# A change to a kernel

A Trainium2 kernel in Tile. Each change is traced through the code before it is run; then its result is given, and at the end why.

## The inputs

The reference program's inputs, by name, type and shape:

~~~text
L0_attn_x: float32 [8, 512, 128]
L0_attn_time_maa_x: float32 [1, 1, 128]
L0_attn_time_maa: float32 [4, 1, 1, 128]
L0_attn_time_maa_w1: float32 [128, 128]
L0_attn_time_maa_w2: float32 [4, 128, 32]
L0_attn_time_decay: float32 [1, 1, 128]
L0_attn_time_decay_w1: float32 [64, 128]
L0_attn_time_decay_w2: float32 [128, 64]
L0_attn_time_aaaaa: float32 [1, 1, 128]
L0_attn_time_aaa_w1: float32 [16, 128]
L0_attn_time_aaa_w2: float32 [128, 16]
L0_attn_time_kkk_w1: float32 [16, 128]
L0_attn_time_kkk_w2: float32 [128, 16]
L0_attn_gate_w1: float32 [128, 128]
L0_attn_gate_w2: float32 [128, 128]
L0_attn_time_misc_a: float32 [1, 1, 128]
L0_attn_ma_w1: float32 [16, 128]
L0_attn_ma_w2: float32 [128, 16]
L0_attn_time_misc_k: float32 [1, 1, 128]
L0_attn_mk_w1: float32 [16, 128]
L0_attn_mk_w2: float32 [128, 16]
L0_attn_receptance: float32 [128, 128]
L0_attn_key_w: float32 [128, 128]
L0_attn_value: float32 [128, 128]
L0_attn_output: float32 [128, 128]
L0_attn_ln_w: float32 [128]
L0_attn_ln_b: float32 [128]
L0_attn_time_faaaa: float32 [128]
L0_ffn_Wr: float32 [48, 128]
L0_ffn_W1: float32 [48, 4, 128, 128]
L0_ffn_b1: float32 [48, 4, 128]
L0_ffn_W2: float32 [48, 4, 128, 32]
L0_ffn_b2: float32 [48, 4, 32]
L1_attn_Wq: float32 [256, 128]
L1_attn_Wk: float32 [256, 128]
L1_attn_Wv: float32 [128, 128]
L1_attn_Wo: float32 [128, 128]
L1_ffn_Wg: float32 [128, 8]
L1_ffn_W1: float32 [8, 128, 512]
L1_ffn_b1: float32 [8, 512]
L1_ffn_W2: float32 [8, 512, 128]
L1_ffn_b2: float32 [8, 128]
L2_attn_qkv_w: float32 [128, 384]
L2_attn_qkv_b: float32 [384]
L2_attn_out_w: float32 [128, 128]
L2_attn_out_b: float32 [128]
L2_attn_g_attn: float32 [128]
L2_attn_b_attn: float32 [128]
L2_attn_g1: float32 [128]
L2_attn_b1: float32 [128]
L2_attn_g2: float32 [128]
L2_attn_b2: float32 [128]
L2_attn_w_ctx: float32 [128, 128]
L2_attn_w_x: float32 [128, 128]
L2_attn_b_inl: float32 [128]
L2_attn_ff_w1: float32 [128, 512]
L2_attn_ff_b1: float32 [512]
L2_attn_ff_w2: float32 [512, 128]
L2_attn_ff_b2: float32 [128]
L2_ffn_w1_w: float32 [512, 128]
L2_ffn_w1_s: float32 [512]
L2_ffn_w2_w: float32 [512, 128]
L2_ffn_w2_s: float32 [512]
L2_ffn_h1_w: float32 [512, 512]
L2_ffn_h1_s: float32 [512]
L2_ffn_h2_w: float32 [512, 512]
L2_ffn_h2_s: float32 [512]
L2_ffn_w3_w: float32 [128, 512]
L2_ffn_w3_s: float32 [128]
L3_attn_W_in: float32 [128, 812]
L3_attn_W_out: float32 [256, 128]
L3_attn_dt_bias: float32 [4]
L3_attn_B_bias: float32 [4, 128]
L3_attn_C_bias: float32 [4, 128]
L3_attn_B_norm_w: float32 [128]
L3_attn_C_norm_w: float32 [128]
L3_attn_D: float32 [4]
L3_ffn_Wq: float32 [128, 128]
L3_ffn_Wk: float32 [128, 128]
L3_ffn_Wv: float32 [128, 128]
L3_ffn_Wo: float32 [128, 128]
L3_ffn_Wff: float32 [128, 128]
~~~

## The kernel

This version passes the check below. Parts that the changes do not touch are left out, as marked.

~~~python
from contextlib import ExitStack, contextmanager
from itertools import chain
import numpy as np
import concourse.bass as bass
import concourse.tile as tile
from concourse import mybir
from concourse.masks import make_identity
F32 = mybir.dt.float32
BF16 = mybir.dt.bfloat16
I32 = mybir.dt.int32
U32 = mybir.dt.uint32
AF = mybir.ActivationFunctionType
ALU = mybir.AluOpType
AX = mybir.AxisListType
PSUM = bass.MemoryType.PSUM
DRAM = bass.MemoryType.DRAM
P = 128
B = 8
T = 512
C = 128
N = B * T
NT = N // P
JT = T // P
H = 16
LAG = 2
# ... lines 26 to 31 left out
        self.parts, self.at, self.n = [], {}, 0
    def add(self, name, a, row=0):
        assert a.ndim == 2 and row + a.shape[0] <= P
        self.parts.append((a, row, self.n))
        self.at[name] = (row, a.shape[0], self.n, a.shape[1])
# ... lines 37 to 44 left out
        self.t, self.at = tile_, at
# ... lines 46 to 52 left out
def bc(ap, axis, n):
    a = ap.unsqueeze(axis)
    shape = list(a.shape)
    shape[axis] = n
    return a.to_broadcast(shape)
class Kern:
    def __init__(self, ctx, tc):
        self.ctx, self.tc, self.nc = ctx, tc, tc.nc
        nc = self.nc
        self.pers = ctx.enter_context(tc.tile_pool(name="pers", bufs=1))
        self.ps = None
        self.dram = ctx.enter_context(tc.tile_pool(name="dram", bufs=1, space=DRAM))
        self.ident = self.pers.tile([P, P], F32, name="ident")
# ... lines 66 to 70 left out
    def banks(self, name, **bufs):
        with self.tc.tile_pool(name=name, bufs=1, space=PSUM) as pool:
            old, self.ps = self.ps, (pool, bufs)
            yield
            self.ps = old
    def psum(self, tag, shape):
        pool, bufs = self.ps
        return pool.tile(list(shape), F32, tag=tag, name=tag, bufs=bufs[tag])
    def pa(self, shape=(P, 512)):
        return self.psum("pa", shape)
    def pf(self, shape=(P, 512)):
        return self.psum("pf", shape)
    def pu(self, n):
        return self.psum("pu", (P, n, 512))
    def evac(self, out, in_):
        self.n_evac += 1
        if self.n_evac % 2:
            self.nc.scalar.copy(out, in_)
        else:
            self.nc.vector.tensor_copy(out, in_)
# ... lines 91 to 98 left out
    def layernorm(self, pool, x, xn, eps, nt=NT, group=8):
        nc = self.nc
        s1 = pool.tile([P, nt], F32, name="ln_s1")
        ss = pool.tile([P, nt], F32, name="ln_ss")
        for g in range(0, nt, group):
            sl = slice(g, g + group)
            nc.vector.tensor_reduce(s1[:, sl], x[:, sl, :], AX.X, ALU.add)
            nc.vector.tensor_scalar(s1[:, sl], s1[:, sl], 1.0 / C, None, ALU.mult)
            nc.vector.tensor_tensor(xn[:, sl, :], x[:, sl, :], bc(s1[:, sl], 2, C), ALU.subtract)
            sq = pool.tile([P, group, C], F32, name="ln_sq")
            nc.scalar.activation(sq, xn[:, sl, :], AF.Square)
            nc.vector.tensor_reduce(ss[:, sl], sq, AX.X, ALU.add)
        std = pool.tile([P, nt], F32, name="ln_std")
        nc.scalar.activation(std, ss, AF.Sqrt, bias=eps, scale=1.0 / C)
        nc.vector.reciprocal(std, std)
        for g in range(0, nt, group):
            sl = slice(g, g + group)
            nc.vector.tensor_tensor(xn[:, sl, :], xn[:, sl, :], bc(std[:, sl], 2, C), ALU.mult)
    def to_features(self, src, dst, nt=NT, scale=None, bias=None):
        nc = self.nc
        for g in range(0, nt, 4):
            ps = self.psum("pa" if "pa" in self.ps[1] else "pf", (P, 4, P))
            for i in range(4):
                nc.tensor.transpose(ps[:, i, :], src[:, g + i, :], self.ident)
            out = dst[:, g * P : (g + 4) * P]
            flat = ps.rearrange("p a b -> p (a b)")
            if scale is not None:
                nc.vector.tensor_scalar(out, flat, scale, bias, ALU.mult, ALU.add)
            else:
                self.evac(out, flat)
# ... lines 129 to 151 left out
    def score(self, kT, qT, g, i0, n_heads, c0, m, q0, pu, stop=True):
# ... lines 153 to 157 left out
    def weigh(self, po, va, at_, i0, n_heads, q0, first, last):
        m = T - q0
        for i in range(n_heads):
            o = slice((i0 + i) * 32, (i0 + i) * 32 + 32)
            self.nc.tensor.matmul(
                po[o, q0:], va[:, i, :], at_[:, i, 0:m], start=first, stop=last
            )
    def normalize(self, pool, out, po, count=None, more=None):
        nc = self.nc
        oT = pool.tile([P, T], F32, name="oT_n")
        self.evac(oT, po)
        ps = self.pf((P, JT, P))
# ... lines 170 to 185 left out
        bufs = [pool.tile([P, JT, H, 32], F32, name=f"{name}{i}") for i in range(2)]
# ... lines 187 to 191 left out
    def project(self, pool, src, w, out, bias=None):
        nc = self.nc
        sT = pool.tile([P, JT * P], F32, name="proj_t")
        self.to_features(src, sT, nt=JT)
        ps = self.pf((P, JT, C))
# ... lines 197 to 221 left out
    one = np.zeros((P, 1), np.float32)
    one[96] = 1.0
# ... lines 224 to 234 left out
    one = np.zeros((64, 1), np.float32)
    one[48] = 1.0
# ... lines 237 to 256 left out
def layer0(k, x, A, at):
# ... lines 258 to 261 left out
    with ExitStack() as ctx:
# ... lines 263 to 266 left out
        xT = cp.tile([P, B, T + 1], F32, name="xT0")
# ... lines 268 to 371 left out
        with tc.tile_pool(name="l0a", bufs=2) as tp, tc.tile_pool(name="l0a1", bufs=1) as tp1:
            xn = tp1.tile([P, NT, C], F32, name="xn0")
# ... lines 374 to 429 left out
        ep = pool("l0e", 2)
        bp = pool("l0b", 1)
        up = pool("l0u", 2)
        def experts(ne=2):
# ... lines 434 to 465 left out
            def output(e):
                py = pys[e] = k.pf((P, 2, P))
# ... lines 468 to 472 left out
                yT = yTs[e] = ep.tile([P, P], F32, name="yT0")
                nc.scalar.activation(yT, py[:, 0, :], AF.Identity, bias=cn["b2"][:, e : e + 1])
            def add(e):
                py = pys.pop(e)
# ... lines 477 to 546 left out
        for jt in range(JT):
# ... lines 548 to 593 left out
            mu = bp.tile([P, P], F32, name="mu")
# ... lines 595 to 615 left out
            for b0 in range(0, B, 4):
                oT = oTs[:, b0 : b0 + 4, :]
# ... lines 618 to 625 left out
    with tc.tile_pool(name="l0z", bufs=2) as zp:
# ... lines 627 to 631 left out
def pack1(i):
# ... lines 633 to 638 left out
    one = np.zeros((4, 2, 16, 2), np.float32)
# ... lines 640 to 652 left out
def choose1(k, cn, xT, idx, gate):
    nc, tc = k.nc, k.tc
    M = E1 * NT
    with tc.tile_pool(name="ch", bufs=1) as pool, tc.tile_pool(name="ch2", bufs=2) as pool2:
        tl = lambda name, shape, dt=F32: pool.tile([P, *shape], dt, name=name)
        ps = k.pa((P, NT, E1))
# ... lines 659 to 698 left out
        ps = k.pa()
# ... lines 700 to 749 left out
            slots = pool2.tile([P, P], F32, name="slots")
# ... lines 751 to 757 left out
class Layer1:
    def __init__(self, k, cp, x, A, at):
# ... lines 760 to 764 left out
        self.xT = cp.tile([P, N], F32, name="xT1")
        self.s = cp.tile([P, NT, C], F32, name="s1")
        self.idx = cp.tile([P, E1, 8], I32, name="idx1")
        self.gate = cp.tile([P, E1, 8], F32, name="gate1")
        self.va2 = [cp.tile([P, JT, H * 9 + 23], F32, name=f"va1{i}") for i in range(2)]
# ... lines 770 to 772 left out
        with tc.tile_pool(name="l1a", bufs=2) as tp, tc.tile_pool(name="l1a1", bufs=1) as tp1:
            xn = tp1.tile([P, NT, C], F32, name="xn1")
# ... lines 775 to 783 left out
        self.qp, self.sp, self.yp = pool("l1q", 2), pool("l1s", LAG + 2), pool("l1y", 2)
# ... lines 785 to 787 left out
    def choice_and_experts(self):
# ... lines 789 to 791 left out
        with k.tc.tile_pool(name="l1w", bufs=2) as wp, k.tc.tile_pool(name="l1e", bufs=2) as ep:
            for e in range(E1):
# ... lines 794 to 814 left out
                for hf in range(2):
                    hT.append(ep.tile([P, 4, 512], F32, name="hT1"))
# ... lines 817 to 824 left out
                for hf in range(2):
                    po = k.pa((P, 4, C))
# ... lines 827 to 843 left out
    def begin(self, b):
        k, nc, cn, qp, xT = self.k, self.k.nc, self.cn, self.qp, self.xT
        q = self.q[b] = {}
        tk = slice(b * T, (b + 1) * T)
        q["qT"] = qp.tile([P, 4, T], F32, name="qT1")
        q["kT"] = qp.tile([P, 2, T], F32, name="kT1")
        for t in range(2):
            ts = slice(t * P, (t + 1) * P)
            ps = k.pa()
            nc.tensor.matmul(ps, cn["Wk"][:, ts], xT[:, tk], start=True, stop=True)
            k.evac(q["kT"][:, t, :], ps)
            yield
            ps = k.pa()
            nc.tensor.matmul(ps, cn["Wq"][:, ts], xT[:, tk], start=True, stop=True)
            for v in range(2):
                own = cn["own"][:, v : v + 1]
                if v:
                    nc.vector.tensor_scalar(q["qT"][:, 2 * t + v, :], ps, own, None, ALU.mult)
                else:
                    nc.scalar.activation(q["qT"][:, 2 * t + v, :], ps, AF.Copy, scale=own)
            yield
        V = qp.tile([P, JT, C], F32, name="V1", bufs=1)
        ps = k.pa((P, JT, C))
        for j in range(JT):
            t0 = (b * JT + j) * P
            nc.tensor.matmul(ps[:, j, :], xT[:, t0 : t0 + P], cn["Wv"], start=True, stop=True)
        nc.vector.tensor_copy(V, ps)
        nc.gpsimd.tensor_copy(
            self.by_head(self.va2[b % 2])[:, :, :, 0:8], V.rearrange("p j (h d) -> p j h d", d=8)
        )
        yield
        ps = k.pa((P, JT, C))
        nc.tensor.matmul(ps, k.half_causal, V, start=True, stop=False)
        for j in range(JT - 1):
            nc.tensor.matmul(
                ps[:, j + 1 :, :], k.half, bc(V[:, j, :], 1, JT - 1 - j), start=False, stop=(j == JT - 2)
            )
        q["hb"] = qp.tile([P, JT, C], F32, name="hb1")
        k.evac(q["hb"], ps)
        q["yb"] = self.yp.tile([P, JT, C], F32, name="yb1")
        yield
# ... lines 885 to 889 left out
        for i, pu in pairs:
# ... lines 891 to 896 left out
        for i, pu in pairs:
# ... lines 898 to 902 left out
    def sums(self, b, g, kc, at_):
        k, nc, q = self.k, self.k.nc, self.q[b]
        va = self.va2[b % 2]
        if kc == 0:
            q["po"] = k.pf()
        po = q["po"]
# ... lines 909 to 914 left out
        if kc == JT - 1:
            q["oT"] = self.yp.tile([P, T], F32, name="oT1")
            k.evac(q["oT"], po)
    def group(self, b, g):
        k, nc, cn, yp, q = self.k, self.k.nc, self.cn, self.yp, self.q[b]
        oT = q["oT"]
        ps = k.pa((P, JT, P))
# ... lines 922 to 924 left out
        of = lambda a: a.rearrange("p t (a i v d) -> p t a i v d", a=2, i=4, v=2)[:, :, g // 2, :, g % 2, :]
# ... lines 926 to 937 left out
        ps = k.pa((P, JT, C))
# ... lines 939 to 942 left out
def layer1(k, x, A, at):
    nc, tc = k.nc, k.tc
    with ExitStack() as ctx:
        ctx.enter_context(k.banks("l1p", pu=2, pf=1, pa=3))
        pool = lambda name, bufs=1: ctx.enter_context(tc.tile_pool(name=name, bufs=bufs))
        L = Layer1(k, pool("l1c"), x, A, at)
        work = ExitStack()
        L.pools(lambda name, bufs: work.enter_context(tc.tile_pool(name=name, bufs=bufs)))
        work.enter_context(tc.manual_schedule(engines={mybir.EngineType.PE}))
        units = [(b, g, kc) for b in range(B) for g in range(4) for kc in range(JT)]
        for _ in L.begin(0):
            pass
        side = L.choice_and_experts()
        held = {}
        front = back = iter(())
        for u in range(len(units) + LAG):
            if u < len(units):
                b, g, kc = units[u]
# ... lines 961 to 965 left out
            if u >= LAG:
                wb, wg, wk = units[u - LAG]
# ... lines 968 to 971 left out
        for _ in chain(back, side):
# ... lines 973 to 981 left out
def pack2(i):
# ... lines 983 to 988 left out
    one = np.zeros((4, 32, 2), np.float32)
    for v in range(2):
        one[:, v * 8 : v * 8 + 8, v] = 1.0
    one = one.reshape(P, 2)
# ... lines 993 to 1019 left out
class BySequence:
    def layernorm(self, x, xn):
        nc = self.k.nc
        s1 = self.sp2.tile([P, JT], F32, name="s1")
        nc.vector.tensor_reduce(s1, x, AX.X, ALU.add)
        nc.vector.tensor_scalar(s1, s1, 1.0 / C, None, ALU.mult)
        nc.vector.tensor_tensor(xn, x, bc(s1, 2, C), ALU.subtract)
        r, v = self.rms(xn, JT, 1e-5)
        nc.vector.tensor_tensor(xn, xn, bc(r, 2, C), ALU.mult)
        return r, v
    def power(self, v):
        r = self.sp2.tile(list(v.shape), F32, name="rs")
        self.k.nc.gpsimd.tensor_tensor(r, v, self.k.minus_half.to_broadcast(list(v.shape)), ALU.pow)
        return r
    def rms(self, x, n, eps, floor=False):
        nc = self.k.nc
        sq = self.tp.tile([P, n, C], F32, name="sq", bufs=1)
        nc.scalar.activation(sq, x, AF.Square)
        ss = self.sp2.tile([P, n], F32, name="ss")
        nc.vector.tensor_reduce(ss, sq, AX.X, ALU.add)
        if floor:
            nc.vector.tensor_scalar(ss, ss, eps * eps, None, ALU.max)
        else:
            nc.vector.tensor_scalar(ss, ss, 1.0 / C, eps, ALU.mult, ALU.add)
        return self.power(ss), ss
class Layer2(BySequence):
    def __init__(self, k, ctx, x, A, at):
# ... lines 1047 to 1061 left out
        self.va2 = [cp.tile([P, JT, H * 9 + 23], F32, name=f"va2{i}") for i in range(2)]
# ... lines 1063 to 1068 left out
        self.sp2 = pool("p", 2)
        self.tp = pool("t", 2)
        self.ep = pool("e", LAG + 2)
# ... lines 1072 to 1075 left out
    def begin(self, b):
        k, nc, cn, tp = self.k, self.k.nc, self.cn, self.tp
        q = self.q[b] = {}
        bt = slice(b * JT, (b + 1) * JT)
        xn = q["xn"] = tp.tile([P, JT, C], F32, name="xn2", bufs=3)
# ... lines 1081 to 1090 left out
        q["xT"] = tp.tile([P, T], F32, name="xT2", bufs=1)
# ... lines 1092 to 1094 left out
        k.to_features(h, xa, nt=JT, scale=cn["g_attn"], bias=cn["b_attn"])
        nc.gpsimd.tensor_tensor(xn, xn, bc(cn["out_b"], 1, JT), ALU.add)
        yield
        q["qT"] = tp.tile([P, 4, T], F32, name="qT2")
        q["kT"] = tp.tile([P, 2, T], F32, name="kT2")
# ... lines 1100 to 1110 left out
                    nc.vector.tensor_scalar(q["qT"][:, g, :], ps, own, bq, ALU.mult, ALU.add)
# ... lines 1112 to 1114 left out
        ps = k.pa((P, JT, C))
# ... lines 1116 to 1123 left out
    def ffn(self, b):
        k, nc, fn, tp = self.k, self.k.nc, self.fn, self.tp
# ... lines 1126 to 1138 left out
        for n in ("h1", "h2"):
            src, hA = hA, hid()
# ... lines 1141 to 1148 left out
        ps = k.pa((P, JT, C))
# ... lines 1150 to 1157 left out
    def strip_scores(self, a, b, g, c0, m, q0, pu, i0, stop=True):
        for n in range(2):
            r = slice((i0 + n) * 32, (i0 + n) * 32 + 32)
            self.k.nc.tensor.matmul(pu[:, n, 0:m], a[r, c0 : c0 + P], b[r, q0 : q0 + m], start=True, stop=stop)
    def maxima(self, b, g, qt):
        k, nc, q = self.k, self.k.nc, self.q[b]
        qT, kT = q["qT"][:, g, :], q["kT"][:, g // 2, :]
        m = (qt + 1) * P
        pairs = [(i, k.pu(2)) for i in (0, 2)]
        for i, pu in pairs:
            self.strip_scores(qT, kT, g, qt * P, m, 0, pu, i, stop=False)
        for i, pu in pairs:
            for w in range(2):
                nc.tensor.matmul(pu[:, w, qt * P : m], k.ident_b, k.neg_b, start=False, stop=True)
        for i, pu in pairs:
            top = self.mpad[g % 2][:, qt, :].rearrange("p (i c) -> p i c", c=32)
            nc.vector.tensor_reduce(top[:, i : i + 2, 16], pu[:, :, 0:m], AX.X, ALU.max)
    def put_maxima(self, b, g):
        k, nc, qT = self.k, self.k.nc, self.q[b]["qT"][:, g, :]
        ps = k.pa((P, JT, P))
        for t in range(JT):
            nc.tensor.transpose(ps[:, t, :], self.mpad[g % 2][:, t, :], k.ident)
        nc.vector.tensor_tensor(qT, qT, ps.rearrange("p a b -> p (a b)"), ALU.add)
    def weights(self, b, g, kc):
        k, nc, q = self.k, self.k.nc, self.q[b]
        m = T - kc * P
        at_ = self.ep.tile([P, 4, T], F32, name="at2")
        pairs = [(i, k.pu(2)) for i in (0, 2)]
        for i, pu in pairs:
            self.strip_scores(q["kT"][:, g // 2, :], q["qT"][:, g, :], g, kc * P, m, kc * P, pu, i)
        for i, pu in pairs:
            nc.scalar.activation(at_[:, i : i + 2, 0:m], pu[:, :, 0:m], AF.Exp, scale=8.0**-0.5)
        k.causal(at_[:, :, 0:P], 4)
        return at_
    def sums(self, b, g, kc, at_):
        k, nc, cn, tp, q = self.k, self.k.nc, self.cn, self.tp, self.q[b]
        va = self.va2[b % 2]
        if kc == 0:
            q["po"] = k.pf()
        po = q["po"]
        heads = [8 * (g // 2) + 2 * i + g % 2 for i in range(4)]
        for i, h in enumerate(heads):
            nc.tensor.matmul(
                po[i * 32 : i * 32 + 32, kc * P :], va[:, kc, h * 9 : h * 9 + 32], at_[:, i, 0 : T - kc * P],
                start=(kc == 0), stop=(kc == JT - 1),
            )
        if kc == JT - 1:
            q["oT"] = tp.tile([P, T], F32, name="oT2")
            k.evac(q["oT"], po)
    def group(self, b, g):
        k, nc, cn, tp, q = self.k, self.k.nc, self.cn, self.tp, self.q[b]
        oT = q["oT"]
        ps = k.pa((P, JT, P))
        for qt in range(JT):
            nc.tensor.transpose(ps[:, qt, :], oT[:, qt * P : (qt + 1) * P], k.ident)
        v = ps.rearrange("p t (h d) -> p t h d", d=32)
        den = self.sp2.tile([P, JT, 4], F32, name="den2")
        nc.vector.reciprocal(den, v[:, :, :, 8])
# ... lines 1216 to 1221 left out
        k.to_features(q["yb"], sT, nt=JT)
        yield
        ps = k.pa((P, JT, C))
        for j in range(JT):
            nc.tensor.matmul(ps[:, j, :], sT[:, j * P : (j + 1) * P], cn["out_w"], start=True, stop=True)
        nc.vector.tensor_tensor(q["xn"], q["xn"], ps, ALU.add)
        ps = k.pa()
        nc.tensor.matmul(ps, cn["out_w"], sT, start=True, stop=True)
        q["ctx"] = tp.tile([P, T], F32, name="ctx2")
        nc.scalar.activation(q["ctx"], ps, AF.Identity, bias=self.out_bc, scale=100.0)
        yield
    def rest(self, b):
        k, nc, cn, tp, q = self.k, self.k.nc, self.cn, self.tp, self.q.pop(b)
        xn = q["xn"]
        h = tp.tile([P, JT, C], F32, name="hr2", bufs=1)
        X = [tp.tile([P, T], F32, name=f"X2_{i}") for i in range(2)]
        self.layernorm(xn, h)
        yield
        yield
        k.to_features(h, X[0], nt=JT, scale=self.g1[:, 0:1], bias=self.g1[:, 1:2])
        yield
        for it in range(ITERS):
            now, then = X[it % 2], X[1 - it % 2]
            ps = k.pa()
            nc.tensor.matmul(ps, cn["w_ctx"], q["ctx"], start=True, stop=False)
            nc.tensor.matmul(ps, cn["w_x"], now, start=False, stop=True)
            u = tp.tile([P, T], F32, name="u2")
            nc.scalar.activation(u, ps, AF.Tanh, bias=cn["b_inl"], scale=0.01)
# ... lines 1250 to 1255 left out
        last, hT = X[ITERS % 2], X[1 - ITERS % 2]
        ps = k.pa((P, JT, P))
        for j in range(JT):
            nc.tensor.transpose(ps[:, j, :], last[:, j * P : (j + 1) * P], k.ident)
        nc.vector.scalar_tensor_tensor(xn, ps, 0.01, xn, ALU.mult, ALU.add)
        self.layernorm(xn, h)
        yield
        yield
        k.to_features(h, hT, nt=JT, scale=cn["g2"], bias=cn["b2"])
        nc.gpsimd.tensor_tensor(xn, xn, bc(cn["ff_b2"], 1, JT), ALU.add)
        yield
        hid = tp.tile([P, 4, T], F32, name="hid2", bufs=3)
        for o in range(4):
            ps = k.pa()
            nc.tensor.matmul(ps, cn["ff_w1"][:, o * P : (o + 1) * P], hT, start=True, stop=True)
            nc.scalar.activation(hid[:, o, :], ps, AF.Gelu, bias=cn["ff_b1"][:, o : o + 1])
        yield
        ps = k.pa((P, JT, C))
# ... lines 1274 to 1279 left out
        nc.vector.tensor_tensor(xn, xn, ps, ALU.add)
        f = q["f"]
        th = tp.tile([P, JT, C], F32, name="th2")
        nc.scalar.activation(th, f, AF.Tanh, scale=0.5)
        nc.vector.scalar_tensor_tensor(th, th, 1.0, f, ALU.add, ALU.mult)
        nc.vector.scalar_tensor_tensor(th, th, 0.5, xn, ALU.mult, ALU.mult)
# ... lines 1286 to 1288 left out
def layer2(k, x, A, at):
    with ExitStack() as ctx:
        ctx.enter_context(k.banks("l2p", pu=2, pf=1, pa=3))
        L = Layer2(k, ctx, x, A, at)
        units = [(b, g, kc) for b in range(B) for g in range(4) for kc in range(JT)]
        held = {}
        ctx.enter_context(k.tc.manual_schedule(engines={mybir.EngineType.PE}))
        for _ in L.begin(0):
            pass
        AHEAD = JT + 1
        for u in range(AHEAD):
            L.maxima(*units[u])
        for _ in L.ffn(0):
            pass
        L.put_maxima(0, 0)
        U = 4 * JT
        front = back = iter(())
        for u in range(len(units) + LAG):
            b, n = divmod(u, U)
            if u < len(units):
                held[u] = L.weights(*units[u])
            next(back, None)
            if n == 1 and b + 1 < B:
                front = chain(L.begin(b + 1), L.ffn(b + 1))
            if u % JT == JT - 1 and u + 1 < len(units):
                L.put_maxima(*units[u + 1][0:2])
            next(front, None)
            if u + AHEAD < len(units):
                L.maxima(*units[u + AHEAD])
            next(back if u % 2 else front, None)
            if u >= LAG:
                wb, g, kc = units[u - LAG]
                L.sums(wb, g, kc, held.pop(u - LAG))
                if kc == JT - 1:
                    back = chain(L.group(wb, g), back)
                    if g == 3:
                        back = chain(back, L.rest(wb))
        for _ in back:
            pass
HM, HP = 4, 64
NA = 32
# ... lines 1330 to 1332 left out
def pack3(i):
# ... lines 1334 to 1336 left out
    p.add("zx", w[:, 0:512])
# ... lines 1338 to 1346 left out
    p.add("kq", rows(np.concatenate([g("B_bias").ravel(), g("C_bias").ravel()])))
    p.add("kqT", np.concatenate([g("B_bias").reshape(HM, C), g("C_bias").reshape(HM, C)]).T)
# ... lines 1349 to 1360 left out
    return (p.at, q.at), {"c3": p.array(), "f3": q.array()}
def softplus(nc, pool, x):
    shape = list(x.shape)
    tl = lambda name: pool.tile(shape, F32, name=name)
# ... lines 1365 to 1370 stand in the diff
    nc.vector.tensor_tensor(q, z, z, ALU.mult)
    nc.vector.tensor_scalar(p, q, 1.0 / 17, None, ALU.mult)
    for n in range(15, 1, -2):
        nc.vector.scalar_tensor_tensor(p, p, 1.0 / n, q, ALU.add, ALU.mult)
    nc.vector.scalar_tensor_tensor(p, p, 1.0, z, ALU.add, ALU.mult)
    nc.vector.tensor_scalar(x, x, 0.0, None, ALU.max)
    nc.vector.scalar_tensor_tensor(x, p, 2.0, x, ALU.mult, ALU.add)
class Layer3:
    def __init__(self, k, ctx, x, A, at, out):
        self.k, self.x, self.out = k, x, out
        nc, tc = k.nc, k.tc
        self.pool = lambda name, bufs=1: ctx.enter_context(tc.tile_pool(name="l3" + name, bufs=bufs))
# ... lines 1383 to 1387 left out
        nc.vector.tensor_scalar(u[:, 0:HM], cn["kqT"][:, HM:], cn["nwT"][:, 0:1], None, ALU.mult)
        nc.vector.tensor_scalar(u[:, HM:], cn["kqT"][:, 0:HM], cn["nwT"][:, 1:2], None, ALU.mult)
        self.wm = cp.tile([P, 2 * HM], F32, name="wm3")
        ps = k.pa()
# ... lines 1392 to 1394 left out
        kq = cn["kq"].rearrange("p (a h n) -> p a h n", a=2, h=HM)
        prod = cp.tile([P, HM, C], F32, name="bb3")
        nc.vector.tensor_tensor(prod, kq[:, 0], kq[:, 1], ALU.mult)
        self.bb = cp.tile([P, HM], F32, name="bbs3")
        nc.vector.tensor_reduce(self.bb, prod, AX.X, ALU.add)
        self.own = cp.tile([P, 4], F32, name="own3")
        nc.vector.tensor_scalar(self.own, self.fn["own"], float(C) ** -0.5, None, ALU.mult)
        self.va2 = [cp.tile([P, JT, C + 24], F32, name=f"va3{i}") for i in range(2)]
        for t in self.va2:
            nc.gpsimd.memset(t, 0.0)
        self.sp2 = self.pool("p", 2)
        self.tp = self.pool("t", 2)
        self.ap = self.pool("a", 1)
# ... lines 1408 to 1443 stand in the diff
        q["kT"] = tp.tile([P, T], F32, name="kT3")
        q["V"] = tp.tile([P, JT, C], F32, name="V3")
# ... lines 1446 to 1451 stand in the diff
            if v % 2:
                nc.vector.tensor_scalar(q["qT"][:, v, :], ps, self.own[:, v : v + 1], None, ALU.mult)
            else:
                nc.scalar.activation(q["qT"][:, v, :], ps, AF.Copy, scale=self.own[:, v : v + 1])
        yield
# ... lines 1457 to 1463 stand in the diff
        yield from self.parameters(q)
    def parameters(self, q):
        k, nc, cn, tp, ap = self.k, self.k.nc, self.cn, self.tp, self.ap
        xT = q["xT"]
        flat = lambda a: a.rearrange("p a b -> p (a b)")
        sm = lambda name, *shape: self.sp2.tile([P, *shape], F32, name=name)
        par = sm("par3", JT, NPAR + 4 + 2 * HM)
        raw = ap.tile([P, JT, 2, C], F32, name="raw3")
        for jt in range(JT):
            o = slice(jt * P, (jt + 1) * P)
            ps = k.pa()
            nc.tensor.matmul(ps[:, 0 : 256 + NPAR], xT[:, o], cn["bcp"], start=True, stop=True)
            c0 = 256 + NPAR
            nc.tensor.matmul(ps[:, c0 + 4 : c0 + 4 + 2 * HM], xT[:, o], self.wm, start=True, stop=True)
# ... lines 1478 to 1495 stand in the diff
        nc.vector.tensor_scalar(a, a, 1e-4, -1.0, ALU.max, ALU.mult)
        v = {n: sm(n + "3", JT, HM) for n in ("adt", "c", "d", "ell", "ein", "eout", "eall", "coef")}
        nc.vector.tensor_tensor(v["adt"], a, dt, ALU.mult)
        nc.vector.tensor_tensor(v["d"], dt, beta[:, 0], ALU.mult)
        nc.vector.tensor_tensor(v["coef"], dt, beta[:, 1], ALU.mult)
        nc.vector.tensor_tensor(v["c"], v["coef"], v["d"], ALU.add)
        yield
        ps = k.pa((P, 3, JT * HM))
        for n, tri in enumerate((k.upto, k.above, k.ones)):
            nc.tensor.matmul(ps[:, n, :], tri, flat(v["adt"]), start=True, stop=True)
# ... lines 1506 to 1513 stand in the diff
        for jt in range(JT):
            for w in range(2):
# ... lines 1516 to 1521 stand in the diff
        nc.vector.tensor_reduce(dot, prod, AX.X, ALU.add)
        meet = par[:, :, NPAR + 4 :].rearrange("p j (a h) -> p j a h", a=2)
        nc.vector.tensor_tensor(meet, meet, bc(rv, 3, HM), ALU.mult)
        kqd = sm("kqd3", JT, HM)
        nc.vector.tensor_tensor(kqd, meet[:, :, 0, :], meet[:, :, 1, :], ALU.add)
        nc.vector.tensor_tensor(kqd, kqd, bc(dot, 2, HM), ALU.add)
# ... lines 1528 to 1533 stand in the diff
        for j in range(JT - 1):
            nc.tensor.matmul(
                ps[:, j + 1 :, :], k.ones, bc(src[:, j, :], 1, JT - 1 - j), start=False, stop=(j == JT - 2)
            )
        theta = ps.rearrange("p a b -> p (a b)")
        n = ap.tile([P, W], F32, name="turns3")
        nc.vector.tensor_scalar(n, theta, 1.0 / (2.0 * np.pi), ROUND, ALU.mult, ALU.add)
# ... lines 1541 to 1546 stand in the diff
        nc.vector.tensor_scalar(t, t, lim, -lim, ALU.min, ALU.max)
        sin, cos = (tp.tile([P, JT, HM, NA], F32, name=nm) for nm in ("sin3", "cos3"))
        of = lambda a: a.rearrange("p j h n -> p (j h n)")
# ... lines 1550 to 1577 stand in the diff
        ps = k.pa((P, HM, P))
        for h in range(HM):
# ... lines 1580 to 1603 stand in the diff
            nc.tensor.matmul(ps[:, h, :], kqT[:, 0, h, :], kqT[:, 1, h, :], start=True, stop=True)
        nc.vector.tensor_tensor(E, E, ps, ALU.mult)
        state = q["state"]
        if jt < JT - 1:
            ph = k.pa((P, HM, HP))
            for h in range(HM):
                nc.tensor.matmul(ph[:, h, :], kq[:, 0, h, :], xe[:, h, :], start=True, stop=True)
            new = tl("state3", HM, HP)
            if state is None:
                nc.vector.tensor_copy(new, ph)
            else:
                nc.vector.tensor_tensor(new, state, bc(v["eall"][:, jt, :], 2, HP), ALU.mult)
                nc.vector.tensor_tensor(new, new, ph, ALU.add)
            q["state"] = new
        yield
# ... lines 1619 to 1629 stand in the diff
        nc.vector.tensor_tensor(yf, yf, z, ALU.mult)
        yield
        ps = k.pa((P, 2, P))
        for w in range(2):
# ... lines 1634 to 1647 stand in the diff
        for i in range(4):
            c0 = (4 * i + g) * 8
            nc.tensor.matmul(
# ... lines 1651 to 1670 stand in the diff
        ps = k.pa((P, JT, C))
        for jt in range(JT):
            for w in range(2):
                nc.tensor.matmul(
                    ps[:, jt, :], q["yT"][:, w, jt, :], cn["W_out"][:, w * C : (w + 1) * C],
                    start=(w == 0), stop=(w == 1),
                )
        nc.scalar.copy(s, ps)
        yield
        z = tp.tile([P, JT, C], F32, name="zo3", bufs=1)
        ps = k.pa((P, JT, C))
        for qt in range(JT):
            for g in range(4):
                nc.tensor.matmul(
                    ps[:, qt, :], q["oT"][:, g, qt * P : (qt + 1) * P], fn["Wo"][:, g * C : (g + 1) * C],
# ... lines 1686 to 1709 stand in the diff
        nc.vector.tensor_tensor(th, th, self.x[:, bt, :], ALU.add)
        nc.sync.dma_start(self.out.rearrange("(j p) c -> p j c", p=P)[:, bt, :], th)
# ... lines 1712 to 1758 stand in the diff
    k.eps_gn = k.eps_tile(0.00064, "eps_gn")
    k.rsqrt2 = k.eps_tile(0.5**0.5, "rsqrt2")
    k.minus_half = k.eps_tile(-0.5, "minus_half")
    k.half = k.pers.tile([P, P], F32, name="half")
    nc.gpsimd.memset(k.half, 0.5)
    k.half_causal = k.pers.tile([P, P], F32, name="half_causal")
    k.causal(k.half_causal, src=k.half)
# ... lines 1766 to 1776 left out
    nc.vector.tensor_copy(k.ident_b, k.ident)
# ... lines 1778 to 1787 left out
    k.causal(k.upto, src=k.ones)
    k.above = k.pers.tile([P, P], F32, name="above")
# ... lines 1790 to 1794 left out
def blocks(tc, out, A, ats):
    with ExitStack() as ctx:
        k = Kern(ctx, tc)
# ... lines 1798 to 1800 left out
        for layer, at in zip(LAYERS, ats):
            layer(k, x, A, at)
def kernel(**inputs):
# ... lines 1804 to 1807 left out
    def give(name, a):
        a = np.ascontiguousarray(a)
        arrays[f"in_{name}_dram"] = a
        A[name] = nc.dram_tensor(
            f"in_{name}_dram", a.shape, mybir.dt.from_np(a.dtype), kind="ExternalInput"
        ).ap()
    give("x", np.asarray(inputs["L0_attn_x"]).reshape(N, C))
    for pack in PACKS:
        at, big = pack(inputs)
        ats.append(at)
# ... lines 1818 to 1823 left out
    return r.results[0]["out_0_dram"].reshape(B, T, C)
~~~

## The check

Each version is built for the chip and then run in the instruction-level simulator with its race detector on. The run must end, and the outputs must be finite and agree with the reference within bounds. A version can fail by a data race, a semaphore race, a deadlock, NaN or inf, wrong values, a read of memory that it has not written, or a refusal by the build. The simulator fills memory that was never written with NaN and refuses most reads of bytes that still belong to an earlier tile. Tile gives a tile its slot at its first write; tiles of one tag take their slots in the order in which the code first writes them, while other ready work may be reordered; a deadlock over slots is found when the kernel is built.

## Change 1, to the kernel above

~~~diff
--- before.py
+++ after.py
@@ -1365,6 +1365,7 @@
     e, z, q, p = tl("sp_e"), tl("sp_z"), tl("sp_q"), tl("sp_p")
     nc.scalar.activation(e, x, AF.Abs)
     nc.scalar.activation(e, e, AF.Exp, scale=-1.0)
+    yield
     nc.vector.tensor_scalar(z, e, 2.0, None, ALU.add)
     nc.vector.reciprocal(z, z)
     nc.vector.tensor_tensor(z, z, e, ALU.mult)
@@ -1408,36 +1409,44 @@
         self.mp = self.pool("m", 2)
         self.ep = self.pool("e", LAG + 2)
         self.q = {}
-    def layernorm(self, x, xn):
-        k, nc = self.k, self.k.nc
-        s1 = self.sp2.tile([P, JT], F32, name="s1")
-        nc.vector.tensor_reduce(s1, x, AX.X, ALU.add)
-        nc.vector.tensor_scalar(s1, s1, 1.0 / C, None, ALU.mult)
-        nc.vector.tensor_tensor(xn, x, bc(s1, 2, C), ALU.subtract)
-        r = self.rms(xn, JT, 1e-5)
-        nc.vector.tensor_tensor(xn, xn, bc(r, 2, C), ALU.mult)
-    def rms(self, x, n, eps, floor=False):
+    def squares(self, x, n, of):
+        sq = self.tp.tile([P, n, C], F32, name="sq" + of, bufs=1)
+        self.k.nc.scalar.activation(sq, x, AF.Square)
+        return sq
+    def root(self, sq, n, eps, of, floor=False):
         nc = self.k.nc
-        sq = self.tp.tile([P, n, C], F32, name="sq", bufs=1)
-        nc.scalar.activation(sq, x, AF.Square)
-        ss = self.sp2.tile([P, n], F32, name="ss")
+        ss = self.sp2.tile([P, n], F32, name="ss" + of)
         nc.vector.tensor_reduce(ss, sq, AX.X, ALU.add)
         if floor:
             nc.vector.tensor_scalar(ss, ss, eps * eps, None, ALU.max)
         else:
             nc.vector.tensor_scalar(ss, ss, 1.0 / C, eps, ALU.mult, ALU.add)
-        r = self.sp2.tile([P, n], F32, name="rs")
+        r = self.sp2.tile([P, n], F32, name="rs" + of)
         nc.gpsimd.tensor_tensor(r, ss, self.k.minus_half.to_broadcast([P, n]), ALU.pow)
         return r
+    def turned(self, src, dst, copy):
+        k = self.k
+        ps = k.pa((P, JT, P))
+        for i in range(JT):
+            k.nc.tensor.transpose(ps[:, i, :], src[:, i, :], k.ident)
+        copy(dst, ps.rearrange("p a b -> p (a b)"))
     def begin(self, b):
         k, nc, cn, fn, tp = self.k, self.k.nc, self.cn, self.fn, self.tp
-        bt = slice(b * JT, (b + 1) * JT)
+        x = self.x[:, b * JT : (b + 1) * JT, :]
         xn = tp.tile([P, JT, C], F32, name="xn3", bufs=1)
-        self.layernorm(self.x[:, bt, :], xn)
+        s1 = self.sp2.tile([P, JT], F32, name="s1")
+        nc.vector.tensor_reduce(s1, x, AX.X, ALU.add)
+        nc.vector.tensor_scalar(s1, s1, 1.0 / C, None, ALU.mult)
+        nc.vector.tensor_tensor(xn, x, bc(s1, 2, C), ALU.subtract)
+        sq = self.squares(xn, JT, "_b")
+        yield
+        r = self.root(sq, JT, 1e-5, "_b")
+        yield
+        nc.vector.tensor_tensor(xn, xn, bc(r, 2, C), ALU.mult)
         yield
         xT = tp.tile([P, T + 1], F32, name="xT3")
         nc.gpsimd.memset(xT[:, T:], 0.0)
-        k.to_features(xn, xT, nt=JT)
+        self.turned(xn, xT[:, 0:T], nc.scalar.copy)
         yield
         q = self.q[b] = {"xT": xT}
         q["qT"] = tp.tile([P, 4, T], F32, name="qT3")
@@ -1446,6 +1455,7 @@
         ps = k.pa()
         nc.tensor.matmul(ps, fn["Wk"], xT[:, 0:T], start=True, stop=True)
         nc.scalar.copy(q["kT"], ps)
+        yield
         ps = k.pa()
         nc.tensor.matmul(ps, fn["Wq"], xT[:, 0:T], start=True, stop=True)
         for v in range(4):
@@ -1457,7 +1467,7 @@
         ps = k.pa((P, JT, C))
         for jt in range(JT):
             nc.tensor.matmul(ps[:, jt, :], xT[:, jt * P : (jt + 1) * P], fn["Wv"], start=True, stop=True)
-        k.evac(q["V"], ps)
+        nc.scalar.copy(q["V"], ps)
         q["oT"] = tp.tile([P, 4, T], F32, name="oT3", bufs=1)
         q["held"], q["po"] = {}, {}
         yield
@@ -1478,18 +1488,21 @@
             nc.tensor.matmul(ps[:, c0 : c0 + 4], xT[:, jt * P + 1 : (jt + 1) * P + 1], cn["trap"], start=True, stop=True)
             nc.scalar.copy(raw[:, jt].rearrange("p a n -> p (a n)"), ps[:, 0:256])
             nc.vector.tensor_copy(par[:, jt, :], ps[:, 256 : c0 + 4 + 2 * HM])
-            if jt % 2:
-                yield
+            yield
         beta = sm("beta3", 2, JT, HM)
         nc.scalar.activation(beta[:, 0], par[:, :, 8:12], AF.Tanh, scale=0.5)
         nc.scalar.activation(beta[:, 1], par[:, :, NPAR : NPAR + 4], AF.Tanh, scale=0.5)
-        nc.vector.tensor_scalar(beta[:, 0], beta[:, 0], 0.5, 0.5, ALU.mult, ALU.add)
-        nc.vector.tensor_scalar(beta[:, 1], beta[:, 1], -0.5, 0.5, ALU.mult, ALU.add)
+        sq = self.squares(raw.rearrange("p j a n -> p (j a) n"), 2 * JT, "_p")
         sp = sm("sp3", 2, JT, HM)
         dt, a = sp[:, 0], sp[:, 1]
         nc.vector.tensor_tensor(dt, par[:, :, 0:4], bc(cn["dt_bias"], 1, JT), ALU.add)
         nc.vector.tensor_copy(a, par[:, :, 4:8])
-        softplus(nc, self.sp2, sp.rearrange("p a b c -> p (a b c)"))
+        grow = softplus(nc, self.sp2, sp.rearrange("p a b c -> p (a b c)"))
+        next(grow)
+        yield
+        next(grow, None)
+        nc.vector.tensor_scalar(beta[:, 0], beta[:, 0], 0.5, 0.5, ALU.mult, ALU.add)
+        nc.vector.tensor_scalar(beta[:, 1], beta[:, 1], -0.5, 0.5, ALU.mult, ALU.add)
         ad = ap.tile([P, JT, HM, NA], F32, name="ad3")
         nc.vector.tensor_tensor(ad, bc(par[:, :, 12:44], 2, HM), bc(dt, 3, NA), ALU.mult)
         src = ad.rearrange("p j h n -> p j (h n)")
@@ -1506,8 +1519,9 @@
         for n, name in enumerate(("ein", "eout", "eall")):
             nc.scalar.activation(flat(v[name]), ps[:, n, :], AF.Exp)
         nc.vector.tensor_scalar(flat(v["ell"]), ps[:, 0, :], -1.0, None, ALU.mult)
+        r = self.root(sq, 2 * JT, 1e-5, "_p")
+        yield
         nc.vector.tensor_tensor(v["eout"], v["eout"], v["c"], ALU.mult)
-        r = self.rms(raw.rearrange("p j a n -> p (j a) n"), 2 * JT, 1e-5)
         rv = r.rearrange("p (j a) -> p j a", a=2)
         BC = tp.tile([P, JT, 2, C], F32, name="BC3")
         nw = cn["nw"].rearrange("p (a n) -> p a n", n=C)
@@ -1516,6 +1530,7 @@
                 nc.vector.scalar_tensor_tensor(
                     BC[:, jt, w, :], raw[:, jt, w, :], rv[:, jt, w : w + 1], nw[:, w, :], ALU.mult, ALU.mult
                 )
+        yield
         prod = ap.tile([P, JT, C], F32, name="prod3")
         nc.vector.tensor_tensor(prod, BC[:, :, 0, :], BC[:, :, 1, :], ALU.mult)
         dot = sm("dot3", JT)
@@ -1528,6 +1543,7 @@
         nc.vector.tensor_tensor(kqd, kqd, bc(self.bb, 1, JT), ALU.add)
         nc.vector.tensor_tensor(v["coef"], v["coef"], kqd, ALU.mult)
         nc.vector.tensor_tensor(v["coef"], bc(cn["D"], 1, JT), v["coef"], ALU.subtract)
+        yield
         W = JT * HM * NA
         ps = k.pa((P, JT, HM * NA))
         nc.tensor.matmul(ps, k.upto, src, start=True, stop=False)
@@ -1541,6 +1557,7 @@
         nc.vector.tensor_scalar(n, n, -ROUND, None, ALU.add)
         t = ap.tile([P, W], F32, name="angle3")
         nc.vector.scalar_tensor_tensor(t, n, -TWO_PI[0], theta, ALU.mult, ALU.add)
+        yield
         for part in TWO_PI[1:]:
             nc.vector.scalar_tensor_tensor(t, n, -part, t, ALU.mult, ALU.add)
         lim = 3.1415925
@@ -1550,28 +1567,33 @@
         nc.scalar.activation(of(sin), t, AF.Sin)
         nc.scalar.activation(n, t, AF.Sin, scale=0.5)
         nc.scalar.activation(n, n, AF.Square)
+        yield
         nc.vector.tensor_scalar(of(cos), n, -2.0, 1.0, ALU.mult, ALU.add)
         q.update(v=v, BC=BC, sin=sin, cos=cos, state=None)
-        q["yT"] = tp.tile([P, 2, JT, P], F32, name="yT3", bufs=1)
+        q["yT"] = tp.tile([P, 2, JT, P], F32, name="yT3")
     def mixer(self, b, jt):
         k, nc, cn, mp, q = self.k, self.k.nc, self.cn, self.mp, self.q[b]
         v, xT = q["v"], q["xT"]
         tl = lambda name, *shape: mp.tile([P, *shape], F32, name=name)
+        one = lambda name, *shape: mp.tile([P, *shape], F32, name=name, bufs=1)
         ps = k.pa()
         nc.tensor.matmul(ps, xT[:, jt * P : (jt + 1) * P], cn["zx"], start=True, stop=True)
         z = tl("z3", 256)
         nc.scalar.activation(z, ps[:, 0:256], AF.Tanh, scale=0.5)
-        nc.vector.scalar_tensor_tensor(z, z, 1.0, ps[:, 0:256], ALU.add, ALU.mult)
-        xv = tl("xv3", HM, HP)
-        nc.scalar.copy(xv.rearrange("p h d -> p (h d)"), ps[:, 256:512])
-        kq = tl("kq3", 2, HM, C)
+        zx = tl("zx3", 512)
+        nc.scalar.copy(zx, ps)
+        xv = zx[:, 256:].rearrange("p (h d) -> p h d", d=HP)
+        kq = one("kq3", 2, HM, C)
         bias = cn["kq"].rearrange("p (a h n) -> p a h n", a=2, h=HM)
         nc.gpsimd.tensor_tensor(kq, bc(q["BC"][:, jt], 2, HM), bias, ALU.add)
+        yield
+        nc.vector.scalar_tensor_tensor(z, z, 1.0, zx[:, 0:256], ALU.add, ALU.mult)
         sn, cs = (bc(q[n][:, jt], 1, 2) for n in ("sin", "cos"))
         x1, x2 = kq[:, :, :, 0:NA], kq[:, :, :, NA : 2 * NA]
-        t = [tl(f"rope{i}", 2, HM, NA) for i in range(4)]
+        t = [one(f"rope{i}", 2, HM, NA) for i in range(4)]
         for i, (a, r) in enumerate(((x1, cs), (x2, sn), (x1, sn), (x2, cs))):
             nc.vector.tensor_tensor(t[i], a, r, ALU.mult)
+        yield
         nc.vector.tensor_tensor(x1, t[0], t[1], ALU.subtract)
         nc.vector.tensor_tensor(x2, t[2], t[3], ALU.add)
         yield
@@ -1580,24 +1602,24 @@
             nc.tensor.matmul(
                 ps[:, h, :], v["adt"][:, jt, h : h + 1].to_broadcast([P, P]), k.upto, start=True, stop=True
             )
-        E = tl("E3", HM, P)
+        E = one("E3", HM, P)
         for h in range(HM):
             nc.scalar.activation(E[:, h, :], ps[:, h, :], AF.Exp, bias=v["ell"][:, jt, h : h + 1])
         k.causal(E, HM)
-        xc = tl("xc3", HM, HP)
+        xc = one("xc3", HM, HP)
         nc.gpsimd.tensor_tensor(xc, xv, bc(v["c"][:, jt, :], 2, HP), ALU.mult)
         y = tl("y3", HM, HP)
         nc.gpsimd.tensor_tensor(y, xv, bc(v["coef"][:, jt, :], 2, HP), ALU.mult)
         if jt < JT - 1:
-            xe = tl("xe3", HM, HP)
+            xe = one("xe3", HM, HP)
             nc.gpsimd.tensor_tensor(xe, xv, bc(v["eout"][:, jt, :], 2, HP), ALU.mult)
         yield
-        kqT = tl("kqT3", 2, HM, C)
+        kqT = one("kqT3", 2, HM, C)
         for w in range(2):
             ps = k.pa((P, HM, P))
             for h in range(HM):
                 nc.tensor.transpose(ps[:, h, :], kq[:, w, h, :], k.ident)
-            k.evac(kqT[:, w], ps)
+            (nc.vector.tensor_copy if w else nc.scalar.copy)(kqT[:, w], ps)
             yield
         ps = k.pa((P, HM, P))
         for h in range(HM):
@@ -1619,11 +1641,12 @@
         py = k.pa((P, 2, HM, HP))
         for h in range(HM):
             nc.tensor.matmul(py[:, 0, h, :], E[:, h, :], xc[:, h, :], start=True, stop=True)
-        nc.vector.tensor_tensor(y, y, py[:, 0], ALU.add)
         if state is not None:
             for h in range(HM):
                 nc.tensor.matmul(py[:, 1, h, :], kqT[:, 1, h, :], state[:, h, :], start=True, stop=True)
-            inter = tl("inter3", HM, HP)
+        nc.vector.tensor_tensor(y, y, py[:, 0], ALU.add)
+        if state is not None:
+            inter = one("inter3", HM, HP)
             nc.vector.tensor_tensor(inter, py[:, 1], bc(v["ein"][:, jt, :], 2, HP), ALU.mult)
             nc.vector.tensor_tensor(y, y, inter, ALU.add)
         yf = y.rearrange("p h d -> p (h d)")
@@ -1634,14 +1657,37 @@
             nc.tensor.transpose(ps[:, w, :], yf[:, w * P : (w + 1) * P], k.ident)
         nc.scalar.copy(q["yT"][:, :, jt, :], ps)
         yield
+    def scores(self, b, u):
+        k, nc, q = self.k, self.k.nc, self.q[b]
+        g, kc = divmod(u, JT)
+        E = self.ep.tile([P, 4, T], F32, name="at3")
+        sm, nm = (self.ep.tile([P, 4], F32, name=n) for n in ("sm3", "nm3"))
+        q["held"][u] = E, sm
+        pus = [k.pu(2) for _ in range(2)]
+        for n in range(4):
+            r = slice(n * 32, n * 32 + 32)
+            nc.tensor.matmul(
+                pus[n // 2][:, n % 2, :], q["kT"][r, kc * P : (kc + 1) * P], q["qT"][r, g, :], start=True, stop=True
+            )
+        for i, pu in enumerate(pus):
+            nc.vector.tensor_reduce(nm[:, 2 * i : 2 * i + 2], pu, AX.X, ALU.max, negate=True)
+            for n in (2 * i, 2 * i + 1):
+                w = slice(n, n + 1)
+                nc.scalar.activation(E[:, n, :], pu[:, n % 2, :], AF.Exp, bias=nm[:, w], accum_out=sm[:, w])
+            yield
+    def scale(self, b, u):
+        k, nc, q = self.k, self.k.nc, self.q[b]
+        g, kc = divmod(u, JT)
+        va = self.va2[b % 2]
+        _, sm = q["held"][u]
+        heads = lambda a: a.rearrange("p (i v d) -> p i v d", v=4, d=8)[:, :, g, :]
+        nc.vector.reciprocal(sm, sm)
+        nc.gpsimd.tensor_tensor(heads(va[:, kc, 0:C]), heads(q["V"][:, kc, :]), bc(sm, 2, 8), ALU.mult)
     def weigh(self, b, u):
         k, nc, q = self.k, self.k.nc, self.q[b]
         g, kc = divmod(u, JT)
         va = self.va2[b % 2]
-        E, sm = q["held"].pop(u)
-        heads = lambda a: a.rearrange("p (i v d) -> p i v d", v=4, d=8)[:, :, g, :]
-        nc.vector.reciprocal(sm, sm)
-        nc.gpsimd.tensor_tensor(heads(va[:, kc, 0:C]), heads(q["V"][:, kc, :]), bc(sm, 2, 8), ALU.mult)
+        E, _ = q["held"].pop(u)
         if kc == 0:
             q["po"][g] = k.pf()
         po = q["po"][g]
@@ -1651,20 +1697,7 @@
                 po[i * 32 : i * 32 + 32, :], va[:, kc, c0 : c0 + 32], E[:, i, :], start=(kc == 0), stop=(kc == JT - 1)
             )
         if kc == JT - 1:
-            k.evac(q["oT"][:, g, :], q["po"].pop(g))
-    def scores(self, b, u):
-        k, nc, q = self.k, self.k.nc, self.q[b]
-        g, kc = divmod(u, JT)
-        E, sm, nm = (self.ep.tile([P, 4, n] if n > 1 else [P, 4], F32, name=nm) for n, nm in ((T, "at3"), (1, "sm3"), (1, "nm3")))
-        q["held"][u] = E, sm
-        pus = [k.psum("pu", (P, T)) for _ in range(4)]
-        for n, pu in enumerate(pus):
-            r = slice(n * 32, n * 32 + 32)
-            nc.tensor.matmul(pu, q["kT"][r, kc * P : (kc + 1) * P], q["qT"][r, g, :], start=True, stop=True)
-        for n, pu in enumerate(pus):
-            w = slice(n, n + 1)
-            nc.vector.tensor_reduce(nm[:, w], pu, AX.X, ALU.max, negate=True)
-            nc.scalar.activation(E[:, n, :], pu, AF.Exp, bias=nm[:, w], accum_out=sm[:, w])
+            nc.scalar.copy(q["oT"][:, g, :], q["po"].pop(g))
     def end(self, b):
         k, nc, cn, fn, tp, q = self.k, self.k.nc, self.cn, self.fn, self.tp, self.q.pop(b)
         s = tp.tile([P, JT, C], F32, name="s3", bufs=1)
@@ -1686,24 +1719,30 @@
                     start=(g == 0), stop=(g == 3),
                 )
         nc.scalar.copy(z, ps)
-        yield
-        r = self.rms(z, JT, 1e-12, floor=True)
+        sq = self.squares(z, JT, "_e")
+        yield
+        r = self.root(sq, JT, 1e-12, "_e", floor=True)
+        yield
         nc.vector.tensor_tensor(z, z, bc(r, 2, C), ALU.mult)
         yield
-        yield
         zT = tp.tile([P, T], F32, name="zT3", bufs=1)
-        k.to_features(z, zT, nt=JT)
+        self.turned(z, zT, nc.vector.tensor_copy)
         yield
         f = tp.tile([P, JT, C], F32, name="f3", bufs=1)
         ps = k.pa((P, JT, C))
         for jt in range(JT):
             nc.tensor.matmul(ps[:, jt, :], zT[:, jt * P : (jt + 1) * P], fn["Wff"], start=True, stop=True)
         nc.scalar.copy(f, ps)
-        r = self.rms(f, JT, 1e-12, floor=True)
+        sq = self.squares(f, JT, "_e")
+        yield
+        r = self.root(sq, JT, 1e-12, "_e", floor=True)
+        yield
         nc.vector.tensor_tensor(f, f, bc(r, 2, C), ALU.mult)
+        yield
         nc.scalar.activation(f, f, AF.Gelu)
         th = tp.tile([P, JT, C], F32, name="th3", bufs=1)
         nc.scalar.activation(th, f, AF.Tanh, scale=0.5)
+        yield
         nc.vector.scalar_tensor_tensor(th, th, 1.0, f, ALU.add, ALU.mult)
         nc.vector.scalar_tensor_tensor(th, th, 0.25, s, ALU.mult, ALU.mult)
         bt = slice(b * JT, (b + 1) * JT)
@@ -1712,47 +1751,45 @@
         yield
 def layer3(k, x, A, at):
     with ExitStack() as ctx:
-        ctx.enter_context(k.banks("l3p", pu=4, pf=1, pa=3))
+        ctx.enter_context(k.banks("l3p", pu=2, pf=1, pa=3))
         L = Layer3(k, ctx, x, A, at, k.out)
-        ctx.enter_context(k.tc.manual_schedule(engines={mybir.EngineType.PE}))
+        E = mybir.EngineType
+        ctx.enter_context(k.tc.manual_schedule(engines={E.PE, E.DVE, E.Activation}))
         for _ in L.begin(0):
             pass
         U = 4 * JT
-        AHEAD = 300
         HEAD = 4
-        running = [L.mixer(0, 0)]
+        mixers, starts, ends = [L.mixer(0, 0)], [], []
+        def step(works):
+            for w in list(works):
+                if next(w, False) is False:
+                    works.remove(w)
         for n in range(B * U + LAG):
             b, u = divmod(n, U)
-            steps = iter(running)
-            def step(share):
-                for _ in range(share):
-                    w = next(steps, None)
-                    if w is not None and next(w, False) is False:
-                        running.remove(w)
+            scores = iter(())
             if b < B:
                 if u == 0 and b + 1 < B:
-                    running.append(L.begin(b + 1))
+                    starts.append(L.begin(b + 1))
                 mb, mu = divmod(n + HEAD, U)
                 if mb < B and mu % 4 == 0 and (mb, mu) != (0, 0):
-                    running.append(L.mixer(mb, mu // 4))
-                steps = iter(list(running))
-                half = (len(running) + 1) // 2
-                with k.tc.high_priority(offset=AHEAD):
-                    L.scores(b, u)
-                step(half)
-            else:
-                half = 0
+                    mixers.append(L.mixer(mb, mu // 4))
+                scores = L.scores(b, u)
+            next(scores, None)
+            step(mixers)
+            step(starts)
+            next(scores, None)
             if n >= LAG:
-                wb, wu = divmod(n - LAG, U)
-                with k.tc.high_priority(offset=AHEAD):
-                    L.weigh(wb, wu)
-                if wu == U - 1:
-                    running.insert(0, L.end(wb))
-            step(len(running))
-        while running:
-            for w in list(running):
-                if next(w, False) is False:
-                    running.remove(w)
+                L.weigh(*divmod(n - LAG, U))
+                if (n - LAG) % U == U - 1:
+                    ends.append(L.end((n - LAG) // U))
+            if 1 <= n <= B * U:
+                L.scale(*divmod(n - 1, U))
+            step(mixers)
+            step(starts)
+            step(ends)
+        while mixers or ends:
+            step(mixers)
+            step(ends)
 def setup(k):
     nc = k.nc
     k.eps5 = k.eps_tile(1e-5, "eps5")
~~~

### Trace

1. The hunks, in order.
 - `softplus` gains a `yield` after its two activations and becomes a generator; tags `sp_*` stay.
 - `layernorm`/`rms` become `squares`/`root` with tags `sq_b`, `sq_p`, `sq_e`, `ss_*`, `rs_*`; `turned` replaces `to_features`.
 - `begin` and `parameters` get more yields; some evacuations move to ScalarE.
 - `yT3` goes from `bufs=1` to the pool's 2.
 - `mixer`: `zx3` is new; `kq3`, `rope0..3`, `E3`, `xc3`, `xe3`, `kqT3`, `inter3` drop from 2 slots to 1 through `one`; two yields are added.
 - `scores` becomes a generator with two 2-bank `pu` tiles; `scale` is split from `weigh`.
 - `end` gets more yields.
 - `layer3`: banks `pu=2`, manual schedule over PE, DVE and Activation, and lists `mixers`, `starts`, `ends`.

2. `softplus`. `grow = softplus(...)`, `next(grow)` runs Abs and Exp, then `next(grow, None)` runs the rest. The first lines of the function (tile creation) run at the first `next`. `beta` is turned from tanh to its final form after the second `next`, and its readers `v["d"]` and `v["coef"]` come later in the code. This closes.

3. PSUM. Each `pu` tile is (P, 2, 512) fp32, which is 4 KiB or 2 banks; two of them take 4, `pf` 1, `pa` 3, in all 8 banks of 2 KiB. The Trainium skill's PSUM page gives 8 banks per partition, so it fits. Each matmul in `scores` writes `pus[n // 2][:, n % 2, :]`, 512 fp32, one bank.

4. Is a `pu` tile kept past its unit? The first `next(scores, None)` issues four matmuls and reads `pus[0]`; the second reads `pus[1]`. The next unit's matmuls come after both in code. `pa` tiles: in the printed segments each `k.pa` tile is consumed before the following `yield` (`theta` is last read by the first `scalar_tensor_tensor` into `t`, ahead of the added yield). Both close.

5. `weigh` and `scale`. In iteration n, `weigh` of n-2 is issued before `scale` of n-1. Unit u is therefore scaled in iteration u+1 and weighed in u+2. The tail: `1 <= n <= B * U` scales the last unit, 127, at n=128, and it is weighed at n=129. `held` spans three units against `LAG + 2` = 4 slots. This closes.

6. `begin(b + 1)` starts at u=0 and is stepped twice per iteration; about 20 segments end near iteration 10, before `mixer(b+1, 0)` is appended at u=12. The name `q["yT"]` is set in its last segment. This closes.

7. Mixer segments, from the code:
 - segment 1: zx matmul, `z`, `zx`, then GpSimd writes `kq`; `yield`.
 - segment 2: DVE finishes `z` and writes `t[0..3]` from `kq`; `yield`.
 - segment 3: DVE reads `t`, rewrites `x1`, `x2` inside `kq`; `yield`.
 - segment 4: `E`, `xc`, `y`, `xe`; segments 5 and 6: transposes of `kq` into `kqT`; segment 7: `E` times scores, state; segment 8: `py`, `inter`; segment 9: `yT`.

8. Steady state: is one slot enough? A mixer appended at iteration n has segments 1, 2 in n, 3, 4 in n+1, 5, 6 in n+2, 7, 8 in n+3, 9 in n+4. The next mixer is appended at n+4, and its segment 1 follows the old one's segment 9, which touches only `y3` and `yT`. `kq3` was last read in segment 6 and `rope` in segment 3. A middle trip, n=4 to 8, therefore has no overlap on single-slot tags, if the mixers are staggered by four iterations.

9. The first trip: are they staggered? `mixers` starts as `[L.mixer(0, 0)]`. At n=0, `divmod(n + HEAD, U)` is divmod(4, 16) = (0, 4); `mu % 4 == 0` and (0, 4) differs from (0, 0), so `L.mixer(0, 1)` is appended at once. Both generators are fresh and sit in the list together. They advance in lockstep.

10. The calls by hand at n=0. First `step(mixers)`: m00 segment 1, then m01 segment 1. Second `step(mixers)`: m00 segment 2, then m01 segment 2. At n=1 the first `step` runs m00 segment 3. DVE code order for the tags is thus: m00 writes `rope0..3`; m01 writes `rope0..3`; m00 reads `rope0..3`.

11. Slots. `t = [one(f"rope{i}", 2, HM, NA) for i in range(4)]` uses `bufs=1`, one slot per tag. The first write of m01's `rope0` needs the release of m00's `rope0`, which depends on all its accessors, including `nc.vector.tensor_tensor(x1, t[0], t[1], ALU.subtract)` in m00 segment 3. That is a DVE instruction that comes later in code.

12. Could DVE take m00 segment 3 first? The line `manual_schedule(engines={E.PE, E.DVE, E.Activation})` now holds DVE to the code's order; the old line held only PE, and the old tags had two slots. With DVE in code order, m01's write stands ahead of the read it waits for. The queue cannot pass it.

13. A second cycle through `kq3`. m01's `kq` is first written by GpSimd in its segment 1 and needs m00's `kq` released, hence the PE transposes of m00 segments 5 and 6, which need `x1`, `x2` from m00 segment 3 on DVE. DVE stands earlier at m01 segment 2, which reads m01's `kq`. The circle closes even without the `rope` tags.

14. Does anything move m01 back? `step` walks `list(works)` and gives every generator one step; no guard waits for m00. `L.begin(0)` has already run out, so both mixers have `q["v"]`, `BC`, `sin` and execute real instructions. The cycle is entered in the first iteration.

15. Remaining places, briefly. `end` has `sq_e` on a single slot used twice in sequence, each `squares` followed by its `root`. GpSimd has no PSUM operand in the added lines. The SBUF total cannot be formed from the printed lines; growth (`zx3`, `yT3`, split tags) is offset by halved mixer tags.

16. Weighing. Data, names, banks and the steady state hold. The start does not: two mixers in lockstep share single-slot tags while DVE is held to code order, so the wait on the slot can never be met, on any schedule. Tile finds such a slot cycle when the kernel is built, ahead of any numerical result. The forecast is a deadlock.

Verdict before the run: it deadlocks (chance of passing: 5 in 100).

### Result

The version deadlocked.

~~~text
DeadlockException: Deadlock detected!
Tile xT3_18942 (needed by I-18943, InstMemset from kernel.py::1448) is waiting for a slot of tag 'xT3' (without tag= or offset=, a tile's tag is its name) of pool 'l3t' (bufs=2); all of that tag's slots are held by xT3_17819, xT3_18089.
Tile kq3_17998 (needed by I-17999, InstTensorTensor from kernel.py::1588) is waiting for a slot of tag 'kq3' (without tag= or offset=, a tile's tag is its name) of pool 'l3m' (bufs=1); all of that tag's slots are held by kq3_17990.
Tile xc3_18083 (needed by I-18084, InstTensorTensor from kernel.py::1610) is waiting for a slot of tag 'xc3' (without tag= or offset=, a tile's tag is its name) of pool 'l3m' (bufs=1); all of that tag's slots are held by xc3_18066.
Tile xe3_18087 (needed by I-18088, InstTensorTensor from kernel.py::1615) is waiting for a slot of tag 'xe3' (without tag= or offset=, a tile's tag is its name) of pool 'l3m' (bufs=1); all of that tag's slots are held by xe3_18070.
If the tiles on a line above must be live at the same time, raise bufs= for their tag or give some of them another tag.
  line 1858, in kernel: with tile.TileContext(nc) as tc:
~~~

## Trying a fix

Step 13 found this cycle: `kq3_17998`, the second mixer's, waits for the single slot held by `kq3_17990`, the first's. The `xc3`, `xe3` and `xT3` lines are further waits. Step 9 names the source; `L.mixer(0, 0)` must run ahead of the four-iteration stagger.

~~~diff
--- before.py
+++ after.py
@@ -1760,5 +1760,7 @@
         U = 4 * JT
         HEAD = 4
-        mixers, starts, ends = [L.mixer(0, 0)], [], []
+        for _ in L.mixer(0, 0):
+            pass
+        mixers, starts, ends = [], [], []
         def step(works):
             for w in list(works):
~~~

Every use of the first mixer's single-slot tiles now precedes `L.mixer(0, 1)` in code. Later mixers start four iterations apart; their single-slot tags end by segment 8, in the fourth iteration. `xT3` for sequence 2 starts after sequence 0's mixers. `yT3`, `state3` and the PSUM tags also fit by count. The SBUF total and a numerical fault hidden by the deadlock remain open; a pass is likely. Chance of passing: 88 in 100.

The patched version passed the check.

The run confirms that finishing the first mixer before the loop removes the deadlock, and that no other failure of the check was hidden behind it; the patched version was not run on a chip. The patch cures the fault. Single-slot tags, yields and held engines stay. It gives up interleaving the first mixer with the first units of scores on the held engines.

## Why change 1 failed

The rule, which the message and the code give, is that a tag's slot must be freed by work that can still be issued. An engine held to code order cannot pass a blocked instruction to reach the release. The passing kernel starts the same two mixers together, but `tl` gave two slots and only PE was held to code order.

On a chip. The build stops while the instructions are being ordered, so no program exists and nothing reaches a chip.

The trace in hindsight. Steps 9 and 10 decided it, and step 13 gives the cycle on `kq3`, one of the four tags that the message prints. The rope cycle of step 11 follows from the code, but the message does not list it, likely because the second mixer's rope writes also lack its `kq`. One detail is false: step 8 says that `kq3` was last read in segment 6, but for `jt < JT - 1` the `ph` matmul of segment 7 still reads `kq[:, 0, h, :]`. Step 13 leaves out that read too; neither changes the forecast: segment 7 also ends before the next staggered mixer begins, and in step 13 one more read only puts the release later. The result fits the reading of step 12 that DVE cannot pass the blocked write but does not settle it: PE is held to code order as well, and there the second mixer's segment 5 transposes, which read its own `kq`, stand ahead of the first mixer's segment 6 transposes, so a `kq3` cycle closes on PE too. The space that step 15 could not total sufficed: the patched version was built with the same tiles. The steady-state stagger of steps 7 and 8 is borne out by that version, which runs the same loop.

To carry over. When a change cuts a tag from two slots to one or holds another engine to code order, write out the first trip of every interleaved generator, not just the steady state, and check that, on each engine held to code order, no instruction that waits for a slot, or for data that such a wait holds back, stands before work that the release of that slot needs.
